# A change to a kernel

A Trainium2 kernel in Tile for eight cores. Each change is traced through the code before it is run; then its result is given, and at the end why.

## The inputs

From the reference program:

~~~python
kernel_name = 'mk_seq_postln_d1_jaxref_r8_ca8631'
~~~

The reference program's inputs, by name, type and shape, before any split over the cores:

~~~text
L0_attn_inputs: bfloat16 [32, 256, 128]
L0_attn_Wq: bfloat16 [128, 64]
L0_attn_Wk: bfloat16 [128, 64]
L0_attn_Wg1: bfloat16 [128, 16]
L0_attn_Wg2: bfloat16 [16, 64]
L0_attn_Wv: bfloat16 [128, 128]
L0_attn_Wg: bfloat16 [128, 128]
L0_attn_bg: bfloat16 [128]
L0_attn_Wo: bfloat16 [128, 128]
L0_ffn_gate_w: bfloat16 [8, 128]
L0_ffn_w1: bfloat16 [8, 128, 512]
L0_ffn_w2: bfloat16 [8, 512, 128]
~~~

## The kernel

This version passes the check below. Lines that stand in the diff are not repeated here, as marked.

~~~python
import concourse.bass as bass
from concourse import mybir
# ... lines 3 to 11 stand in the diff
H = 16
DK = 4
DV = 8
E = 8
F = 512
EPS = 1e-5
def input_shard_spec():
    return {"L0_attn_inputs": (("core_a", "core_b", "hbm"), None, None)}
def kernel(tc, ins, outs):
    nc = tc.nc
    x_d = ins["L0_attn_inputs"]
    out_d = outs[0]
    V, S, G, T = nc.vector, nc.scalar, nc.gpsimd, nc.tensor
# ... lines 25 to 312 stand in the diff
            nc.sync.dma_start(out=ov[b], in_=every[b][:])
~~~

## The check

Each version is built for the chip and then run in the instruction-level simulator with its race detector on. The run must end, and the outputs must be finite and agree with the reference within bounds. A version can fail by a data race, a semaphore race, a deadlock, NaN or inf, wrong values, a read of memory that it has not written, or a refusal by the build. The simulator fills memory that was never written with NaN and refuses most reads of bytes that still belong to an earlier tile. Tile gives a tile its slot at its first write; tiles of one tag take their slots in the order in which the code first writes them, while other ready work may be reordered; a deadlock over slots is found when the kernel is built.

## Change 1, to the kernel above

~~~diff
--- before.py
+++ after.py
@@ -3,9 +3,11 @@
 BF = mybir.dt.bfloat16
 F32 = mybir.dt.float32
 I32 = mybir.dt.int32
+U32 = mybir.dt.uint32
 ALU = mybir.AluOpType
 ACTF = mybir.ActivationFunctionType
 AX = mybir.AxisListType
+ET = mybir.EngineType
 B = 4
 L = 256
 D = 128
@@ -25,288 +27,495 @@
     with tc.sbuf_pool(name="const", bufs=1) as cp, \
          tc.sbuf_pool(name="work", bufs=2) as wp, \
          tc.psum_pool(name="ps", bufs=2) as pp:
+        fins = [cp.tile([128, 2, D], BF, name=f"fin{b}") for b in range(B)]
+        every = [cp.tile([128, 8, 2 * D], BF, name=f"every{b}") for b in range(B)]
+        def load(name, shape, src):
+            t = cp.tile(shape, BF, name=name)
+            nc.sync.dma_start(out=t[:], in_=src)
+            return t
         x_sb = cp.tile([128, B, 2, D], BF, name="x_sb")
         xv = x_d.rearrange("b (p i) d -> p b i d", i=2)
-        nc.sync.dma_start(out=x_sb[:, 0:2], in_=xv[:, 0:2])
-        wg1_sb = cp.tile([128, 16], BF, name="wg1_sb")
-        S.dma_start(out=wg1_sb[:], in_=ins["L0_attn_Wg1"][:, :])
-        wg2_sb = cp.tile([16, 64], BF, name="wg2_sb")
-        S.dma_start(out=wg2_sb[:], in_=ins["L0_attn_Wg2"][:, :])
+        wg1_sb = load("wg1_sb", [128, 16], ins["L0_attn_Wg1"][:, :])
+        nc.sync.dma_start(out=x_sb[:, 0:1], in_=xv[:, 0:1])
+        wg2_sb = load("wg2_sb", [16, 64], ins["L0_attn_Wg2"][:, :])
         wkv_sb = cp.tile([128, 192], BF, name="wkv_sb")
         nc.sync.dma_start(out=wkv_sb[:, 0:64], in_=ins["L0_attn_Wk"][:, :])
-        S.dma_start(out=wkv_sb[:, 64:192], in_=ins["L0_attn_Wv"][:, :])
-        wq_sb = cp.tile([128, 64], BF, name="wq_sb")
-        nc.sync.dma_start(out=wq_sb[:], in_=ins["L0_attn_Wq"][:, :])
+        nc.sync.dma_start(out=wkv_sb[:, 64:192], in_=ins["L0_attn_Wv"][:, :])
+        nc.sync.dma_start(out=x_sb[:, 1:2], in_=xv[:, 1:2])
+        wq_sb = load("wq_sb", [128, 64], ins["L0_attn_Wq"][:, :])
         nc.sync.dma_start(out=x_sb[:, 2:4], in_=xv[:, 2:4])
-        wg_sb = cp.tile([128, 128], BF, name="wg_sb")
-        nc.sync.dma_start(out=wg_sb[:], in_=ins["L0_attn_Wg"][:, :])
-        bg_sb = cp.tile([128, 2, 128], BF, name="bg_sb")
-        wo_sb = cp.tile([128, 128], BF, name="wo_sb")
-        nc.sync.dma_start(out=wo_sb[:], in_=ins["L0_attn_Wo"][:, :])
-        gw_sb = cp.tile([8, 128], BF, name="gw_sb")
-        nc.sync.dma_start(out=gw_sb[:], in_=ins["L0_ffn_gate_w"][:, :])
+        wg_sb = load("wg_sb", [128, 128], ins["L0_attn_Wg"][:, :])
+        bg_sb = cp.tile([128, 128], BF, name="bg_sb")
+        V.memset(bg_sb[:], 0.0)
+        nc.sync.dma_start(out=bg_sb[0:1, :], in_=ins["L0_attn_bg"][:].unsqueeze(0))
+        wo_sb = load("wo_sb", [128, 128], ins["L0_attn_Wo"][:, :])
+        gw_sb = load("gw_sb", [8, 128], ins["L0_ffn_gate_w"][:, :])
         w1_sb = cp.tile([128, E, F], BF, name="w1_sb")
         w2_sb = cp.tile([128, E, 4, D], BF, name="w2_sb")
         for e2 in range(4):
             es = slice(2 * e2, 2 * e2 + 2)
             nc.sync.dma_start(out=w1_sb[:, es], in_=ins["L0_ffn_w1"][es].rearrange("e d f -> d e f"))
             nc.sync.dma_start(out=w2_sb[:, es], in_=ins["L0_ffn_w2"][es].rearrange("e (p q) d -> p e q d", q=4))
+        xT = [cp.tile([128, L], BF, name=f"xT{b}") for b in range(B)]
+        kv = [cp.tile([128, 2, 192], BF, name=f"kv{b}") for b in range(B)]
+        kvp = [cp.tile([128, 2, 512], BF, name=f"kvp{b}") for b in range(B)]
+        q_sb = [cp.tile([128, 4, L], BF, name=f"q{b}") for b in range(B)]
+        g_sb = [cp.tile([128, 4, L], F32, name=f"g{b}") for b in range(B)]
+        st_sb = [cp.tile([128, 4, L], BF, name=f"st{b}") for b in range(B)]
+        gate = [cp.tile([128, 2, D], BF, name=f"gate{b}") for b in range(B)]
+        s_t = [cp.tile([128, L], BF, name=f"s{k}") for k in range(3)]
+        wf = cp.tile([128, 2, 128], BF, name="wf")
         ident = cp.tile([128, 128], BF, name="ident")
-        G.memset(ident[:], 0.0)
-        G.affine_select(out=ident[:], in_=ident[:], compare_op=ALU.not_equal, fill=1.0, base=0,
-                        pattern=[[-1, 128]], channel_multiplier=1)
-        exp_e = cp.tile([128, 512], BF, name="exp_e")
-        G.memset(exp_e[:], 1.0)
-        G.affine_select(out=exp_e[:], in_=exp_e[:], compare_op=ALU.is_ge, fill=0.0, base=0,
-                        pattern=[[1, 512]], channel_multiplier=-8)
-        G.affine_select(out=exp_e[:], in_=exp_e[:], compare_op=ALU.is_ge, fill=0.0, base=7,
-                        pattern=[[-1, 512]], channel_multiplier=8)
+        red = cp.tile([128, 32], BF, name="red")
         ones_sb = cp.tile([128, 128], BF, name="ones_sb")
-        G.memset(ones_sb[:], 1.0)
-        G.memset(bg_sb[:], 0.0)
-        for i in range(2):
-            S.dma_start(out=bg_sb[0:1, i], in_=ins["L0_attn_bg"][:].unsqueeze(0))
+        cen = cp.tile([128, 128], BF, name="cen")
         neghalf = cp.tile([128, 2], F32, name="neghalf")
-        G.memset(neghalf[:], -0.5)
         iota8 = cp.tile([128, 2, 8], F32, name="iota8")
-        G.iota(iota8[:], pattern=[[0, 2], [1, 8]], base=0, channel_multiplier=0,
-               allow_small_or_imprecise_dtypes=True)
-        rowi = cp.tile([128, 1], I32, name="rowi")
-        G.iota(rowi[:], pattern=[[0, 1]], base=0, channel_multiplier=1)
-        coli = cp.tile([128, 32], I32, name="coli")
-        G.iota(coli[:], pattern=[[1, 32]], base=0, channel_multiplier=0)
-        rh = cp.tile([128, 1], I32, name="rh")
-        V.tensor_scalar(rh[:], rowi[:], 5, None, op0=ALU.logical_shift_right)
-        rd = cp.tile([128, 1], I32, name="rd")
-        V.tensor_scalar(rd[:], rowi[:], 7, None, op0=ALU.bitwise_and)
-        chh = cp.tile([128, 32], I32, name="chh")
-        V.tensor_scalar(chh[:], coli[:], 3, None, op0=ALU.logical_shift_right)
-        cdd = cp.tile([128, 32], I32, name="cdd")
-        V.tensor_scalar(cdd[:], coli[:], 7, None, op0=ALU.bitwise_and)
-        mh = cp.tile([128, 32], F32, name="mh")
-        V.tensor_tensor(mh[:], chh[:], rh[:].to_broadcast([128, 32]), op=ALU.is_equal)
-        md = cp.tile([128, 32], F32, name="md")
-        V.tensor_tensor(md[:], cdd[:], rd[:].to_broadcast([128, 32]), op=ALU.is_equal)
-        red = cp.tile([128, 32], BF, name="red")
-        V.scalar_tensor_tensor(out=red[:], in0=md[:], scalar=0.125, in1=mh[:], op0=ALU.subtract, op1=ALU.mult)
-        wq_rep = cp.tile([128, 64, 8], BF, name="wq_rep")
-        V.tensor_copy(wq_rep[:], wq_sb[:].unsqueeze(2).to_broadcast([128, 64, 8]))
-        V.tensor_scalar_mul(wkv_sb[:, 0:64], wkv_sb[:, 0:64], 0.5)
-        wg1t_ps = pp.tile([16, 128], BF, name="wg1t_ps", tag="S")
-        T.transpose(wg1t_ps[:], wg1_sb[:], ident[:])
-        wg1t = cp.tile([16, 128], BF, name="wg1t")
-        V.tensor_copy(wg1t[:], wg1t_ps[:])
-        wf_ps = pp.tile([128, 64], F32, name="wf_ps", tag="S")
-        T.matmul(wf_ps[:], lhsT=wg1t[:], rhs=wg2_sb[:], start=True, stop=True)
-        wf = cp.tile([128, 2, 128], BF, name="wf")
-        V.memset(wf[:], 0.0)
-        V.tensor_copy(wf[:, 0, 0:64], wf_ps[:])
-        V.tensor_tensor(wf[:, 1, 0:64], wf_ps[:], wf[:, 0, 0:64], op=ALU.subtract)
-        def router_weights():
-            gsum = cp.tile([8, 1], F32, name="gsum")
-            V.reduce_sum(gsum[:], gw_sb[:], axis=AX.X)
-            V.tensor_scalar_mul(gsum[:], gsum[:], 1.0 / D)
-            gwc = cp.tile([8, 128], F32, name="gwc")
-            V.tensor_scalar(gwc[:], gw_sb[:], gsum[:], None, op0=ALU.subtract)
-            gwh = cp.tile([8, 2, 128], BF, name="gwh")
-            V.tensor_copy(gwh[:, 0], gwc[:])
-            V.tensor_tensor(gwh[:, 1], gwc[:], gwh[:, 0], op=ALU.subtract)
-            gt_ps = pp.tile([128, 2, 8], BF, name="gt_ps", tag="S")
+        eps_sb = cp.tile([128, 1], F32, name="eps_sb")
+        gt = cp.tile([128, 2, 8], BF, name="gt")
+        wog = cp.tile([128, 8], BF, name="wog")
+        SEQZ = {0: (0, 0), 1: (1, 0), 2: (2, 0), 3: (2, 1)}
+        def bank(shape, dt, name):
+            return pp.tile(shape, dt, name=name, tag="S", bufs=4)
+        def pair(shape, dt, name):
+            return pp.tile(shape, dt, name=name, tag="A", bufs=2)
+        def constants():
+            S.preload_act_table_set("natural_log_exp_and_others")
+            V.memset(ident[:], 0.0)
+            G.affine_select(out=ident[:], in_=ident[:], compare_op=ALU.not_equal, fill=1.0, base=0,
+                            pattern=[[-1, 128]], channel_multiplier=1)
+            rowi = cp.tile([128, 1], I32, name="rowi")
+            G.iota(rowi[:], pattern=[[0, 1]], base=0, channel_multiplier=1)
+            coli = cp.tile([128, 32], I32, name="coli")
+            G.iota(coli[:], pattern=[[1, 32]], base=0, channel_multiplier=0)
+            G.iota(iota8[:], pattern=[[0, 2], [1, 8]], base=0, channel_multiplier=0,
+                   allow_small_or_imprecise_dtypes=True)
+            V.memset(wf[:], 0.0)
+            for k in range(3):
+                V.memset(s_t[k][:, 0:1], -30000.0)
+            V.memset(ones_sb[:], 1.0)
+            V.memset(eps_sb[:], EPS)
+            V.memset(neghalf[:], -0.5)
+            rh = cp.tile([128, 1], I32, name="rh")
+            V.tensor_scalar(rh[:], rowi[:], 5, None, op0=ALU.logical_shift_right)
+            rd = cp.tile([128, 1], I32, name="rd")
+            V.tensor_scalar(rd[:], rowi[:], 7, None, op0=ALU.bitwise_and)
+            chh = cp.tile([128, 32], I32, name="chh")
+            V.tensor_scalar(chh[:], coli[:], 3, None, op0=ALU.logical_shift_right)
+            cdd = cp.tile([128, 32], I32, name="cdd")
+            V.tensor_scalar(cdd[:], coli[:], 7, None, op0=ALU.bitwise_and)
+            mh = cp.tile([128, 32], F32, name="mh")
+            V.tensor_tensor(mh[:], chh[:], rh[:].to_broadcast([128, 32]), op=ALU.is_equal)
+            md = cp.tile([128, 32], F32, name="md")
+            V.tensor_tensor(md[:], cdd[:], rd[:].to_broadcast([128, 32]), op=ALU.is_equal)
+            V.tensor_scalar(md[:], md[:], -0.125, 0.5, op0=ALU.add, op1=ALU.mult)
+            V.tensor_tensor(red[:], md[:], mh[:], op=ALU.mult)
+            G.tensor_scalar(cen[:], ident[:], 1.0, -1.0 / D, op0=ALU.mult, op1=ALU.add)
+        def rep(m, j):
+            return m[:, j * 16:(j + 1) * 16].unsqueeze(2).to_broadcast([128, 16, DV])
+        def xt(b, eng="V"):
+            ps = bank([128, 2, 128], BF, "xt_ps")
+            for i in range(2):
+                T.transpose(ps[:, i], x_sb[:, b, i], ident[:])
+            o = xT[b][:].rearrange("d (p i) -> d i p", i=2)
+            if eng == "V":
+                V.tensor_copy(o, ps[:])
+            else:
+                S.copy(o, ps[:])
+        def fused_gate_weight_a():
+            ps = bank([16, 128], BF, "wg1t_ps")
+            T.transpose(ps[:], wg1_sb[:], ident[:])
+            t = cp.tile([16, 128], BF, name="wg1t")
+            V.tensor_copy(t[:], ps[:])
+            return t
+        def fused_gate_weight_b(wg1t):
+            ps = bank([128, 64], F32, "wf_ps")
+            T.matmul(ps[:], lhsT=wg1t[:], rhs=wg2_sb[:], start=True, stop=True)
+            V.tensor_copy(wf[:, 0, 0:64], ps[:])
+            V.tensor_copy(wf[:, 1, 64:128], ps[:])
+        def z_mm(seqs):
+            ps = bank([128, L], F32, "z_ps")
+            for n, b in enumerate(seqs):
+                T.matmul(ps[:], lhsT=wf[:, n], rhs=xT[b][:], start=(n == 0), stop=(n == len(seqs) - 1))
+            return ps
+        ut = {}
+        def z_abs(k, z):
+            ut[k] = wp.tile([128, L], F32, name="u")
+            S.activation(ut[k][:], z[:], ACTF.Abs)
+        def z_exp(k):
+            S.activation(ut[k][:], ut[k][:], ACTF.Exp, scale=-1.0)
+        def z_ln(k):
+            S.activation(ut[k][:], ut[k][:], ACTF.Ln, bias=1.0)
+        def z_s(k, z):
+            V.scalar_tensor_tensor(out=s_t[k][:, 1:], in0=z[:, 1:], scalar=0.0, in1=ut[k][:, 1:],
+                                   op0=ALU.min, op1=ALU.subtract)
+        def kv_mm(b):
+            ps = bank([128, 2, 192], F32, "kv_ps")
+            for i in range(2):
+                T.matmul(ps[:, i], lhsT=xT[b][:, i * 128:(i + 1) * 128], rhs=wkv_sb[:], start=True, stop=True)
+            return ps
+        def kv_prod(eng, b, i, src):
+            kk = src[:, i, 0:64].rearrange("p (h k) -> p h k", k=DK).unsqueeze(3).to_broadcast([128, H, DK, DV])
+            vv = src[:, i, 64:192].rearrange("p (h v) -> p h v", v=DV).unsqueeze(2).to_broadcast([128, H, DK, DV])
+            eng.tensor_tensor(kvp[b][:, i].rearrange("p (h k v) -> p h k v", k=DK, v=DV), kk, vv, op=ALU.mult)
+        def kvt_new():
+            return bank([128, 4, L], BF, "kvt_ps")
+        def kvt_tr(ps, b, i):
+            for j in range(4):
+                T.transpose(ps[:, j, i * 128:(i + 1) * 128], kvp[b][:, i, j * 128:(j + 1) * 128], ident[:])
+        def ge_mm(ps, b, js):
+            k, half = SEQZ[b]
+            for j in js:
+                T.matmul(ps[:, j], lhsT=rep(ident[:, half * 64:half * 64 + 64], j), rhs=s_t[k][:], start=True, stop=True)
+        def g_exp(ps, b, lo, hi):
+            S.activation(g_sb[b][:, lo:hi], ps[:, lo:hi], ACTF.Exp, scale=1.0 / 16.0)
+        def q_mm(ps, b, js, off=0):
+            for j in js:
+                T.matmul(ps[:, j - off], lhsT=rep(wq_sb[:, :], j), rhs=xT[b][:], start=True, stop=True)
+        def scan(b, kvt, lo, hi):
+            f = lambda a: a[:, lo:hi].rearrange("p j t -> p (j t)")
+            V.tensor_tensor_scan(out=f(st_sb[b]), data0=f(g_sb[b]), data1=f(kvt), initial=0.0, op0=ALU.mult, op1=ALU.add)
+        def qs(eng, b, lo, hi):
+            eng.tensor_tensor(st_sb[b][:, lo:hi], st_sb[b][:, lo:hi], q_sb[b][:, lo:hi], op=ALU.mult)
+        def gate_mm(b):
+            ps = bank([128, 2, 128], F32, "g_ps")
+            T.matmul(ps[:], lhsT=ones_sb[:], rhs=bg_sb[:].unsqueeze(1).to_broadcast([128, 2, 128]), start=True, stop=False)
+            for i in range(2):
+                T.matmul(ps[:, i], lhsT=xT[b][:, i::2], rhs=wg_sb[:], start=False, stop=(i == 1))
+            return ps
+        def gate_silu(b):
+            S.activation(gate[b][:], gate_mm(b)[:], ACTF.Silu)
+        def router_weights_a():
+            ps = bank([128, 8], BF, "gwt_ps")
+            T.transpose(ps[:], gw_sb[:], ident[0:8, 0:8])
+            gwt = cp.tile([128, 8], BF, name="gwt")
+            V.tensor_copy(gwt[:], ps[:])
+            wt = bank([128, 128], BF, "wot_ps")
+            T.transpose(wt[:], wo_sb[:], ident[:])
+            wot = cp.tile([128, 128], BF, name="wot")
+            S.copy(wot[:], wt[:])
+            return gwt, wot
+        def router_weights_b(gwt):
+            ps = bank([128, 8], F32, "gtc_ps")
+            T.matmul(ps[:], lhsT=cen[:], rhs=gwt[:], start=True, stop=True)
+            V.tensor_copy(gt[:, 0], ps[:])
+            V.tensor_tensor(gt[:, 1], ps[:], gt[:, 0], op=ALU.subtract)
+        def router_weights_c(wot):
+            ps = bank([128, 8], F32, "wog_ps")
             for k in range(2):
-                T.transpose(gt_ps[:, k], gwh[:, k], ident[0:8, 0:8])
-            gt = cp.tile([128, 2, 8], BF, name="gt")
-            V.tensor_copy(gt[:], gt_ps[:])
-            wot_ps = pp.tile([128, 128], BF, name="wot_ps", tag="S")
-            T.transpose(wot_ps[:], wo_sb[:], ident[:])
-            wot = cp.tile([128, 128], BF, name="wot")
-            S.copy(wot[:], wot_ps[:])
-            wog_ps = pp.tile([128, 8], F32, name="wog_ps", tag="S")
-            for k in range(2):
-                T.matmul(wog_ps[:], lhsT=wot[:], rhs=gt[:, k], start=(k == 0), stop=(k == 1))
-            wog = cp.tile([128, 8], BF, name="wog")
-            V.tensor_copy(wog[:], wog_ps[:])
-            return gt, wog
-        xT = [cp.tile([128, L], BF, name=f"xT{b}") for b in range(B)]
-        s_sb = [cp.tile([128, L], BF, name=f"s{b}") for b in range(B)]
-        q_sb = [cp.tile([128, 4, L], BF, name=f"q{b}") for b in range(B)]
-        kvt = [cp.tile([128, 4, L], BF, name=f"kvt{b}") for b in range(B)]
-        g_sb = [cp.tile([128, 4, L], F32, name=f"g{b}") for b in range(B)]
-        gate = [cp.tile([128, 2, D], BF, name=f"gate{b}") for b in range(B)]
-        def front(b):
-            xt_ps = pp.tile([128, 2, 128], BF, name="xt_ps", tag="S")
-            for i in range(2):
-                T.transpose(xt_ps[:, i], x_sb[:, b, i], ident[:])
-            V.tensor_copy(xT[b][:].rearrange("d (p i) -> d i p", i=2), xt_ps[:])
-            z_ps = pp.tile([128, L], F32, name="z_ps", tag="S")
-            for k in range(2):
-                T.matmul(z_ps[:], lhsT=wf[:, k], rhs=xT[b][:], start=(k == 0), stop=(k == 1))
-            a = wp.tile([128, L], F32, name="a")
-            S.activation(a[:], z_ps[:], ACTF.Abs)
-            u = wp.tile([128, L], F32, name="u")
-            S.activation(u[:], a[:], ACTF.Exp, scale=-1.0)
-            S.activation(u[:], u[:], ACTF.Ln, bias=1.0)
-            V.scalar_tensor_tensor(out=s_sb[b][:], in0=z_ps[:], scalar=0.0, in1=u[:], op0=ALU.min, op1=ALU.subtract)
-            V.memset(s_sb[b][:, 0:1], -30000.0)
-            kv_ps = pp.tile([128, 2, 192], F32, name="kv_ps", tag="S")
-            for i in range(2):
-                T.matmul(kv_ps[:, i], lhsT=xT[b][:, i * 128:(i + 1) * 128], rhs=wkv_sb[:], start=True, stop=True)
-            kv = wp.tile([128, 2, 192], BF, name="kv")
-            S.copy(kv[:], kv_ps[:])
-            kvp = wp.tile([128, 2, 512], BF, name="kvp")
-            for i in range(2):
-                kk = kv[:, i, 0:64].rearrange("p (h k) -> p h k", k=DK).unsqueeze(3).to_broadcast([128, H, DK, DV])
-                vv = kv[:, i, 64:192].rearrange("p (h v) -> p h v", v=DV).unsqueeze(2).to_broadcast([128, H, DK, DV])
-                eng = V if b == 0 else G
-                eng.tensor_tensor(kvp[:, i].rearrange("p (h k v) -> p h k v", k=DK, v=DV), kk, vv, op=ALU.mult)
-            kvt_ps = pp.tile([128, 4, L], BF, name="kvt_ps", tag="S")
-            for j in range(4):
-                for i in range(2):
-                    T.transpose(kvt_ps[:, j, i * 128:(i + 1) * 128], kvp[:, i, j * 128:(j + 1) * 128], ident[:])
-            S.copy(kvt[b][:], kvt_ps[:])
-            ge_ps = pp.tile([128, 4, L], F32, name="ge_ps", tag="A")
-            for j in range(4):
-                T.matmul(ge_ps[:, j], lhsT=exp_e[:, j * 128:(j + 1) * 128], rhs=s_sb[b][:], start=True, stop=True)
-            S.activation(g_sb[b][:], ge_ps[:], ACTF.Exp, scale=1.0 / 16.0)
-            q_ps = pp.tile([128, 4, L], F32, name="q_ps", tag="A")
-            for j in range(4):
-                T.matmul(q_ps[:, j], lhsT=wq_rep[:].rearrange("p a c -> p (a c)")[:, j * 128:(j + 1) * 128], rhs=xT[b][:], start=True, stop=True)
-            S.copy(q_sb[b][:], q_ps[:])
-        def gates(b):
-            g_ps = pp.tile([128, 2, 128], F32, name="g_ps", tag="S")
-            T.matmul(g_ps[:], lhsT=ones_sb[:], rhs=bg_sb[:], start=True, stop=False)
-            for i in range(2):
-                T.matmul(g_ps[:, i], lhsT=xT[b][:, i::2], rhs=wg_sb[:], start=False, stop=(i == 1))
-            S.activation(gate[b][:], g_ps[:], ACTF.Silu)
-        def rsqrt_newton(out, v, shape, name):
-            iv = wp.tile(shape, I32, name=name + "_i")
-            V.tensor_scalar(iv[:], v.bitcast(I32), 1, None, op0=ALU.logical_shift_right)
-            y = wp.tile(shape, F32, name=name + "_y")
-            V.tensor_scalar(y[:].bitcast(I32), iv[:], -1, 1597463007, op0=ALU.mult, op1=ALU.add)
-            nh = wp.tile(shape, F32, name=name + "_n")
-            V.tensor_scalar_mul(nh[:], v, -0.5)
-            t = wp.tile(shape, F32, name=name + "_t")
-            for it in range(2):
-                V.tensor_tensor(t[:], y[:], y[:], op=ALU.mult)
-                V.tensor_tensor(t[:], t[:], nh[:], op=ALU.mult)
-                V.scalar_tensor_tensor(out=(out if it == 1 else y[:]), in0=t[:], scalar=1.5, in1=y[:],
-                                       op0=ALU.add, op1=ALU.mult)
-        def attn(b, gt, wog):
-            st = wp.tile([128, 4, L], BF, name="st")
-            V.tensor_tensor_scan(out=st[:].rearrange("p j t -> p (j t)"), data0=g_sb[b][:].rearrange("p j t -> p (j t)"),
-                                 data1=kvt[b][:].rearrange("p j t -> p (j t)"), initial=0.0, op0=ALU.mult, op1=ALU.add)
-            V.tensor_tensor(st[:], st[:], q_sb[b][:], op=ALU.mult)
-            o_ps = pp.tile([128, 2, D], F32, name="o_ps", tag="S")
+                T.matmul(ps[:], lhsT=wot[:], rhs=gt[:, k], start=(k == 0), stop=(k == 1))
+            V.tensor_copy(wog[:], ps[:])
+        X1, X1T, CW = {}, {}, {}
+        def rsqrt_act(out, v):
+            S.activation(out, v, ACTF.Ln, bias=eps_sb[:])
+            S.activation(out, out, ACTF.Exp, scale=-0.5)
+        def back(b):
+            first = b == 0
+            st = st_sb[b]
+            o_ps = bank([128, 2, D], F32, "o_ps")
             for i in range(2):
                 for j in range(4):
                     T.matmul(o_ps[:, i, j * 32:(j + 1) * 32], lhsT=st[:, j, i::2], rhs=red[:], start=True, stop=True)
+            of = o_ps[:].rearrange("p i d -> p (i d)")
             sq = wp.tile([128, 2 * D], F32, name="sq")
-            S.activation(sq[:], o_ps[:].rearrange("p i d -> p (i d)"), ACTF.Square, scale=float(DV) ** -0.5)
+            S.activation(sq[:], of, ACTF.Square, scale=float(DV) ** -0.5)
+            yield
             var = wp.tile([128, 32], F32, name="var")
             V.reduce_sum(var[:], sq[:].rearrange("p (h v) -> p h v", v=DV), axis=AX.X)
-            V.tensor_scalar_add(var[:], var[:], EPS)
             rs = wp.tile([128, 32], F32, name="rs")
-            rsqrt_newton(rs[:], var[:], [128, 32], "gn")
+            if first:
+                yield
+                rsqrt_act(rs[:], var[:])
+                yield
+            else:
+                V.tensor_scalar_add(var[:], var[:], EPS)
+                iv = wp.tile([128, 32], I32, name="iv")
+                yield
+                V.tensor_scalar(iv[:], var[:].bitcast(I32), 1, None, op0=ALU.logical_shift_right)
+                V.tensor_scalar(iv[:], iv[:], -1, 1597463007, op0=ALU.mult, op1=ALU.add)
+                yield
+                y = iv[:].bitcast(F32)
+                r = wp.tile([128, 32], F32, name="r")
+                V.tensor_tensor(r[:], y, y, op=ALU.mult)
+                V.tensor_tensor(r[:], r[:], var[:], op=ALU.mult)
+                t = wp.tile([128, 32], F32, name="t")
+                V.tensor_scalar(t[:], r[:], 0.375, -1.25, op0=ALU.mult, op1=ALU.add)
+                yield
+                V.tensor_tensor(t[:], t[:], r[:], op=ALU.mult)
+                V.scalar_tensor_tensor(out=rs[:], in0=t[:], scalar=1.875, in1=y, op0=ALU.add, op1=ALU.mult)
+            gr = wp.tile([128, 2 * D], BF, name="gr")
+            (V if first else G).tensor_tensor(
+                gr[:].rearrange("p (h v) -> p h v", v=DV), gate[b][:].rearrange("p i (h v) -> p (i h) v", v=DV),
+                rs[:].unsqueeze(2).to_broadcast([128, 32, DV]), op=ALU.mult)
+            if not first:
+                yield
             on = wp.tile([128, 2 * D], BF, name="on")
-            V.tensor_tensor(on[:].rearrange("p (h v) -> p h v", v=DV), o_ps[:].rearrange("p i (h v) -> p (i h) v", v=DV),
-                            rs[:].unsqueeze(2).to_broadcast([128, 32, DV]), op=ALU.mult)
-            V.tensor_tensor(on[:], on[:], gate[b][:].rearrange("p i d -> p (i d)"), op=ALU.mult)
-            ot_ps = pp.tile([128, 2, 128], BF, name="ot_ps", tag="S")
+            V.tensor_tensor(on[:], of, gr[:], op=ALU.mult)
+            ot_ps = bank([128, 2, 128], BF, "ot_ps")
             for i in range(2):
                 T.transpose(ot_ps[:, i], on[:, i * 128:(i + 1) * 128], ident[:])
             ot = wp.tile([128, 2, 128], BF, name="ot")
             S.copy(ot[:], ot_ps[:])
-            r_ps = pp.tile([128, 2, D], F32, name="r_ps", tag="S")
-            for i in range(2):
-                T.matmul(r_ps[:, i], lhsT=ot[:, i], rhs=wo_sb[:], start=True, stop=True)
-            lg_ps = pp.tile([128, 2, 8], F32, name="lg_ps", tag="S")
-            for i in range(2):
-                T.matmul(lg_ps[:, i], lhsT=xT[b][:, i::2], rhs=gt[:, 0], start=True, stop=False)
-                T.matmul(lg_ps[:, i], lhsT=xT[b][:, i::2], rhs=gt[:, 1], start=False, stop=False)
-                T.matmul(lg_ps[:, i], lhsT=ot[:, i], rhs=wog[:], start=False, stop=True)
-            r = wp.tile([128, 2, D], F32, name="r")
-            V.tensor_tensor(r[:], r_ps[:], x_sb[:, b], op=ALU.add)
-            mv, rstd = ln_stats(r, "l1")
+            yield
+            r_ps = bank([128, 2, 136], F32, "r_ps")
+            for i in range(2):
+                T.matmul(r_ps[:, i, 0:128], lhsT=xT[b][:, i::2], rhs=ident[:], start=True, stop=False)
+                T.matmul(r_ps[:, i, 0:128], lhsT=ot[:, i], rhs=wo_sb[:], start=False, stop=True)
+            for i in range(2):
+                T.matmul(r_ps[:, i, 128:136], lhsT=xT[b][:, i::2], rhs=gt[:, 0], start=True, stop=False)
+                T.matmul(r_ps[:, i, 128:136], lhsT=xT[b][:, i::2], rhs=gt[:, 1], start=False, stop=False)
+                T.matmul(r_ps[:, i, 128:136], lhsT=ot[:, i], rhs=wog[:], start=False, stop=True)
+            bs = wp.tile([128, 2, 6], F32, name="bs")
+            mv = wp.tile([128, 2, 2], F32, name="mv")
+            for i in range(2):
+                V.bn_stats(bs[:, i], r_ps[:, i, 0:128])
+            for i in range(2):
+                V.bn_aggr(mv[:, i], bs[:, i])
+            rstd = wp.tile([128, 2], F32, name="rstd")
+            if first:
+                rsqrt_act(rstd[:].unsqueeze(2), mv[:, :, 1:2])
+                S.preload_act_table_set("silu_and_others")
+            else:
+                ve = wp.tile([128, 2], F32, name="ve")
+                V.tensor_scalar_add(ve[:].unsqueeze(2), mv[:, :, 1:2], EPS)
+                G.tensor_tensor(rstd[:], ve[:], neghalf[:], op=ALU.pow)
+            lg = wp.tile([128, 2, 8], F32, name="lg")
+            V.tensor_copy(lg[:], r_ps[:, :, 128:136])
+            mx = wp.tile([128, 2, 8], F32, name="mx")
+            ix = wp.tile([128, 2, 8], U32, name="ix")
+            for i in range(2):
+                V.max(mx[:, i], lg[:, i])
+            for i in range(2):
+                V.max_index(ix[:, i], mx[:, i], lg[:, i])
+            yield
             x1 = wp.tile([128, 2, D], BF, name="x1", bufs=3)
             for i in range(2):
-                V.tensor_scalar(x1[:, i], r[:, i], mv[:, i, 0:1], rstd[:, i:i + 1], op0=ALU.subtract, op1=ALU.mult)
-            x1t_ps = pp.tile([128, 2, 128], BF, name="x1t_ps", tag="S")
+                V.tensor_scalar(x1[:, i], r_ps[:, i, 0:128], mv[:, i, 0:1], rstd[:, i:i + 1], op0=ALU.subtract, op1=ALU.mult)
+            x1t_ps = bank([128, 2, 128], BF, "x1t_ps")
             for i in range(2):
                 T.transpose(x1t_ps[:, i], x1[:, i], ident[:])
             x1t = wp.tile([128, 2, 128], BF, name="x1t")
+            X1[b], X1T[b] = x1, x1t
             V.tensor_copy(x1t[:], x1t_ps[:])
-            lg = wp.tile([128, 2, 8], F32, name="lg")
-            V.tensor_copy(lg[:], lg_ps[:])
-            mx = wp.tile([128, 2, 8], F32, name="mx")
-            ix = wp.tile([128, 2, 8], mybir.dt.uint32, name="ix")
-            for i in range(2):
-                V.max(mx[:, i], lg[:, i])
-                V.max_index(ix[:, i], mx[:, i], lg[:, i])
+            yield
             dl = wp.tile([128, 2, 1], F32, name="dl")
-            V.tensor_tensor(dl[:], mx[:, :, 0:1], mx[:, :, 1:2], op=ALU.subtract)
-            V.tensor_tensor(dl[:], dl[:], rstd[:].unsqueeze(2), op=ALU.mult)
+            G.tensor_tensor(dl[:], mx[:, :, 0:1], mx[:, :, 1:2], op=ALU.subtract)
+            G.tensor_tensor(dl[:], dl[:], rstd[:].unsqueeze(2), op=ALU.mult)
             th = wp.tile([128, 2, 1], F32, name="th")
             S.activation(th[:], dl[:], ACTF.Tanh, scale=0.5)
+            yield
             w01 = wp.tile([128, 2, 2], F32, name="w01")
-            V.tensor_scalar(w01[:, :, 0:1], th[:], 0.5, 0.5, op0=ALU.mult, op1=ALU.add)
-            V.tensor_scalar(w01[:, :, 1:2], th[:], -0.5, 0.5, op0=ALU.mult, op1=ALU.add)
+            G.tensor_scalar(w01[:, :, 0:1], th[:], 0.5, 0.5, op0=ALU.mult, op1=ALU.add)
+            G.tensor_scalar(w01[:, :, 1:2], th[:], -0.5, 0.5, op0=ALU.mult, op1=ALU.add)
             c0 = wp.tile([128, 2, 8], F32, name="c0")
             c1 = wp.tile([128, 2, 8], F32, name="c1")
             for k, c in enumerate((c0, c1)):
                 V.tensor_tensor(c[:], iota8[:], ix[:, :, k:k + 1].to_broadcast([128, 2, 8]), op=ALU.is_equal)
-                V.tensor_tensor(c[:], c[:], w01[:, :, k:k + 1].to_broadcast([128, 2, 8]), op=ALU.mult)
-            cw = wp.tile([128, 2, 8], F32, name="cw", bufs=3)
-            V.tensor_tensor(cw[:], c0[:], c1[:], op=ALU.add)
-            return x1, x1t, cw
-        def ln_stats(r, name):
-            bs = wp.tile([128, 2, 6], F32, name=name + "_bs")
-            mv = wp.tile([128, 2, 2], F32, name=name + "_mv")
-            for i in range(2):
-                V.bn_stats(bs[:, i], r[:, i])
+                G.tensor_tensor(c[:], c[:], w01[:, :, k:k + 1].to_broadcast([128, 2, 8]), op=ALU.mult)
+            CW[b] = wp.tile([128, 2, 8], F32, name="cw", bufs=3)
+            G.tensor_tensor(CW[b][:], c0[:], c1[:], op=ALU.add)
+            yield
+        def late_scan(b):
+            kvt = kvt_new()
+            kvt_tr(kvt, b, 0)
+            kvt_tr(kvt, b, 1)
+            yield
+            for h in range(2):
+                qp = bank([128, 2, L], F32, "qh_ps")
+                q_mm(qp, b, (2 * h, 2 * h + 1), off=2 * h)
+                scan(b, kvt, 2 * h, 2 * h + 1)
+                S.copy(q_sb[b][:, 2 * h:2 * h + 2], qp[:])
+                yield
+                scan(b, kvt, 2 * h + 1, 2 * h + 2)
+                qs(G, b, 2 * h, 2 * h + 2)
+                yield
+        def gate_gen(b):
+            gate_silu(b)
+            yield
+        HB, ACC, YP = {}, {}, {}
+        def w1(u):
+            b, e = divmod(u, E)
+            HB[u] = pair([128, 4, L], F32, "h_ps")
+            for q in range(4):
+                T.matmul(HB[u][:, q], lhsT=w1_sb[:, e, q::4], rhs=X1T[b][:].rearrange("p i t -> p (i t)"),
+                         start=True, stop=True)
+        def silu(u):
+            h = wp.tile([128, 4, L], BF, name="h", bufs=3)
+            S.activation(h[:], HB[u][:], ACTF.Silu)
+            HB[u] = h
+        def w2(u):
+            b, e = divmod(u, E)
+            h = HB.pop(u)
+            if e % 2 == 0:
+                YP[b] = bank([128, 2, 2, D], F32, "y_ps")
+            for i in range(2):
+                for q in range(4):
+                    T.matmul(YP[b][:, e % 2, i], lhsT=h[:, q, i * 128:(i + 1) * 128], rhs=w2_sb[:, e, q],
+                             start=(q == 0), stop=(q == 3))
+        def combine(u):
+            b, e = divmod(u, E)
+            if e == 0:
+                ACC[b] = wp.tile([128, 2, D], F32, name="acc")
+            acc = ACC[b]
+            if u >= B * E - 2:
+                for i in range(2):
+                    V.scalar_tensor_tensor(out=acc[:, i], in0=YP[b][:, e % 2, i], scalar=CW[b][:, i, e:e + 1], in1=acc[:, i],
+                                           op0=ALU.mult, op1=ALU.add)
+            elif e % 2 == 1:
+                ty = wp.tile([128, 2, 2, D], BF, name="ty", bufs=3)
+                V.tensor_tensor(ty[:], YP[b][:],
+                                CW[b][:, :, e - 1:e + 1].rearrange("p i a -> p a i").unsqueeze(3).to_broadcast([128, 2, 2, D]),
+                                op=ALU.mult)
+                for k in range(2):
+                    G.tensor_tensor(acc[:], (X1[b] if e == 1 and k == 0 else acc)[:], ty[:, k], op=ALU.add)
+        def ln2(b):
+            last = b == B - 1
+            acc = ACC[b]
+            bs = wp.tile([128, 2, 6], F32, name="bs2")
+            mv = wp.tile([128, 2, 2], F32, name="mv2")
+            for i in range(2):
+                V.bn_stats(bs[:, i], acc[:, i])
+            for i in range(2):
                 V.bn_aggr(mv[:, i], bs[:, i])
-            ve = wp.tile([128, 2], F32, name=name + "_ve")
+            ve = wp.tile([128, 2], F32, name="ve2")
             V.tensor_scalar_add(ve[:].unsqueeze(2), mv[:, :, 1:2], EPS)
-            rstd = wp.tile([128, 2], F32, name=name + "_rs")
+            rstd = wp.tile([128, 2], F32, name="rstd2")
             G.tensor_tensor(rstd[:], ve[:], neghalf[:], op=ALU.pow)
-            return mv, rstd
-        def moe(b, x1, x1t, cw, fin):
-            acc = wp.tile([128, 2, D], F32, name="acc")
-            for e in range(E):
-                h_ps = pp.tile([128, 4, L], F32, name="h_ps", tag="A")
-                for q in range(4):
-                    T.matmul(h_ps[:, q], lhsT=w1_sb[:, e, q::4], rhs=x1t[:].rearrange("p i t -> p (i t)"),
-                             start=True, stop=True)
-                h = wp.tile([128, 4, L], BF, name="h", bufs=3)
-                S.activation(h[:], h_ps[:], ACTF.Silu)
-                y_ps = pp.tile([128, 2, D], F32, name="y_ps", tag="Y")
-                for i in range(2):
-                    for q in range(4):
-                        T.matmul(y_ps[:, i], lhsT=h[:, q, i * 128:(i + 1) * 128], rhs=w2_sb[:, e, q],
-                                 start=(q == 0), stop=(q == 3))
-                for i in range(2):
-                    V.scalar_tensor_tensor(out=acc[:, i], in0=y_ps[:, i], scalar=cw[:, i, e:e + 1],
-                                           in1=(x1[:, i] if e == 0 else acc[:, i]), op0=ALU.mult, op1=ALU.add)
-            mv, rstd = ln_stats(acc, "l2")
-            for i in range(2):
-                V.tensor_scalar(fin[:, i], acc[:, i], mv[:, i, 0:1], rstd[:, i:i + 1], op0=ALU.subtract, op1=ALU.mult)
-        fins = [cp.tile([128, 2, D], BF, name=f"fin{b}") for b in range(B)]
-        every = [cp.tile([128, 8, 2 * D], BF, name=f"every{b}") for b in range(B)]
-        for b in range(B):
-            front(b)
-        gt, wog = router_weights()
-        for b in range(B):
-            gates(b)
-        st = {}
-        st[0] = attn(0, gt, wog)
-        for b in range(B):
-            if b + 1 < B:
-                st[b + 1] = attn(b + 1, gt, wog)
-            moe(b, *st[b], fins[b])
+            for i in range(2):
+                (V if last else G).tensor_scalar(fins[b][:, i], acc[:, i], mv[:, i, 0:1], rstd[:, i:i + 1],
+                                                 op0=ALU.subtract, op1=ALU.mult)
         ov = out_d.rearrange("(r b) (p i) d -> b p r (i d)", b=B, i=2)
         with tc.collective(replica_groups=[list(range(8))], shared_outs=[e[:] for e in every], sems=B) as cc:
             incs = []
-            for b in range(B):
+            def send(b):
                 incs.append(cc.remote_dma_broadcast_einops(every[b][:], fins[b][:].rearrange("p i d -> p (i d)"),
                                                            remote_sem=cc.sems[b], repeat="R p f -> S p R f"))
+            with tc.manual_schedule(engines={ET.PE, ET.Activation, ET.DVE, ET.Pool}):
+                constants()
+                wg1t = fused_gate_weight_a()
+                xt(0)
+                fused_gate_weight_b(wg1t)
+                z0 = z_mm([0])
+                z_abs(0, z0)
+                kv0 = kv_mm(0)
+                S.copy(kv[0][:], kv0[:])
+                z_exp(0)
+                z_ln(0)
+                kv_prod(V, 0, 0, kv[0])
+                kv_prod(G, 0, 1, kv[0])
+                kvt = {0: kvt_new()}
+                kvt_tr(kvt[0], 0, 0)
+                xt(1)
+                z1 = z_mm([1])
+                z_s(0, z0)
+                z_abs(1, z1)
+                z_exp(1)
+                ge = pair([128, 4, L], F32, "ge_ps")
+                ge_mm(ge, 0, (0, 1))
+                kvt_tr(kvt[0], 0, 1)
+                ge_mm(ge, 0, (2, 3))
+                qp = pair([128, 4, L], F32, "q_ps")
+                q_mm(qp, 0, range(4))
+                gp = gate_mm(0)
+                gn = wp.tile([128, 2, D], F32, name="gn", bufs=1)
+                V.tensor_scalar(gn[:], gp[:], -80.0, None, op0=ALU.max)
+                g_exp(ge, 0, 0, 1)
+                scan(0, kvt[0], 0, 1)
+                g_exp(ge, 0, 1, 2)
+                scan(0, kvt[0], 1, 2)
+                z_ln(1)
+                z_s(1, z1)
+                g_exp(ge, 0, 2, 3)
+                S.copy(q_sb[0][:, 0:2], qp[:, 0:2])
+                scan(0, kvt[0], 2, 3)
+                g_exp(ge, 0, 3, 4)
+                S.copy(q_sb[0][:, 2:4], qp[:, 2:4])
+                qs(V, 0, 0, 2)
+                kv1 = kv_mm(1)
+                S.copy(kv[1][:], kv1[:])
+                for i in range(2):
+                    kv_prod(G, 1, i, kv[1])
+                scan(0, kvt[0], 3, 4)
+                qs(V, 0, 2, 4)
+                ge = pair([128, 4, L], F32, "ge_ps")
+                ge_mm(ge, 1, range(4))
+                kvt[1] = kvt_new()
+                kvt_tr(kvt[1], 1, 0)
+                kvt_tr(kvt[1], 1, 1)
+                S.activation(gn[:], gn[:], ACTF.Exp, scale=-1.0)
+                S.activation(gn[:], gn[:], ACTF.Ln, bias=1.0)
+                S.activation(gn[:], gn[:], ACTF.Exp, scale=-1.0)
+                V.tensor_tensor(gate[0][:], gn[:], gp[:], op=ALU.mult)
+                for b in (2, 3):
+                    xt(b)
+                bk = back(0)
+                next(bk)
+                g_exp(ge, 1, 0, 4)
+                z23 = z_mm([2, 3])
+                next(bk)
+                scan(1, kvt[1], 0, 1)
+                next(bk)
+                gwt, wot = router_weights_a()
+                router_weights_b(gwt)
+                router_weights_c(wot)
+                z_abs(2, z23)
+                z_exp(2)
+                next(bk)
+                z_ln(2)
+                scan(1, kvt[1], 1, 2)
+                z_s(2, z23)
+                for b in (2, 3):
+                    kvb = kv_mm(b)
+                    S.copy(kv[b][:], kvb[:])
+                    for i in range(2):
+                        kv_prod(G, b, i, kv[b])
+                ge2 = pair([128, 4, L], F32, "ge_ps")
+                ge_mm(ge2, 2, range(4))
+                g_exp(ge2, 2, 0, 4)
+                ge3 = pair([128, 4, L], F32, "ge_ps")
+                ge_mm(ge3, 3, range(4))
+                g_exp(ge3, 3, 0, 4)
+                next(bk)
+                scan(1, kvt[1], 2, 3)
+                qp1 = pair([128, 4, L], F32, "q_ps")
+                q_mm(qp1, 1, range(4))
+                next(bk)
+                scan(1, kvt[1], 3, 4)
+                w1(0)
+                next(bk)
+                silu(0)
+                S.copy(q_sb[1][:], qp1[:])
+                qs(V, 1, 0, 4)
+                next(bk)
+                gate_silu(1)
+                gens = {"b1": back(1), "b2": back(2), "b3": back(3), "s2": late_scan(2), "s3": late_scan(3),
+                        "g2": gate_gen(2), "g3": gate_gen(3)}
+                plan = {}
+                def put(name, *slots):
+                    for s in slots:
+                        plan.setdefault(s, []).append(name)
+                put("b1", 0, 1, 1, 2, 2, 3, 4, 5, 6, 7)
+                put("s2", 0, 2, 3, 4, 5)
+                put("g2", 6)
+                put("b2", 7, 8, 9, 9, 10, 10, 11, 12, 13, 14)
+                put("s3", 8, 10, 11, 12, 13)
+                put("g3", 14)
+                put("b3", 15, 16, 17, 17, 18, 18, 19, 20, 21, 22)
+                U = B * E
+                for u in range(U):
+                    if u + 1 < U:
+                        w1(u + 1)
+                    w2(u)
+                    if u + 1 < U:
+                        silu(u + 1)
+                    combine(u)
+                    for name in plan.get(u, []):
+                        next(gens[name], None)
+                    if u % E == 1 and u > E:
+                        ln2(u // E - 1)
+                        send(u // E - 1)
+                ln2(B - 1)
+                send(B - 1)
             for b in range(B):
                 cc.wait_inc(cc.sems[b], incs[b], acquire=[every[b][:]])
         for b in range(B):
~~~

### Trace

1. Hunks.
 - Header: adds `U32` and `ET`.
 - Loads: all on `nc.sync`. `x_sb` arrives in three pieces, `bg_sb` shrinks to [128,128], and `fins` and `every` are declared first.
 - Constants: `exp_e`, `wq_rep` and the wkv scaling go; `cen`, `eps_sb`, `s_t[0..2]` and a block-wise `wf` come.
 - PSUM tags: `S` with bufs=4 and `A` with bufs=2; `Y` goes.
 - Stages become small functions and generators (`back`, `late_scan`, `gate_gen`), issued under `tc.manual_schedule` for PE, ACT, DVE and Pool.
 - MoE: `y_ps` holds two experts, and the combine moves partly to Pool.
 - `send(b)` moves into the loop.

2. PSUM space. The largest `S` tiles are `kvt_ps` (4*256*2 = 2048 B), `y_ps` (2*2*128*4 = 2048 B) and `qh_ps` (2*256*4 = 2048 B), one bank each. `A` tiles are 4*256*4 = 4096 B, two banks. 4*1 + 2*2 = 8 banks, exactly the memory. Each matmul output stays inside one bank: `ps[:, j]` is 1 KiB, two per bank.

3. SBUF. `every` 16 KiB, `w1`/`w2` 16, `g` 16, `q` 8, `st` 8, `kvp` 8, `kv` 3, `fins`, `gate`, `xT` 2 each; `wp` adds a few tens. This is far below about 208 KiB.

4. Could the fixed engine order deadlock over `S` in the prologue? Live tiles in emission order:
 - At `z_mm([1])`: `z0` and `kvt[0]`. `z_s(0, z0)` comes later in the code, but two slots are free. Even a wait on `z0` would close, since that `z_s` needs only `z_ln(0)` and earlier DVE work.
 - At `kv_mm(1)`: `kvt[0]` and `gp`.
 - At `z23`: `kvt[1]`, still needed by `scan(1, kvt[1], 3, 4)`, and `o_ps`; the two `xt` tiles have emitted copies.

5. A strictly rotating slot would put `z23` (15th `S` tile) on `kvt[1]` (11th), whose last scan follows `z_s(2, z23)` on DVE: a cycle. Slots, however, come from a free pool at first write, so `z23` takes a freed one.
 The tightest point is `router_weights_a`: `kvt[1]`, `o_ps`, `z23` and `gwt_ps` make four. `wot_ps` follows the emitted `V.tensor_copy(gwt[:], ps[:])`; `gtc_ps` follows `S.copy(wot[:], wt[:])`. Every needed release is emitted before the allocation that needs it.

6. `S` in the loop.
 - u=0: `y`, `o_ps`(1), `kvt`(2): three.
 - u=2: new `y`, `o_ps`, `kvt`, then `qh_ps`: four, and `S.copy` frees the last.
 - u=3: `on` is emitted before `ot_ps`, freeing `o_ps`.
 - u=4: `y`, `r_ps`, `kvt`, `qh_ps`: four, `ot_ps` already copied.
 - u=5: the second `y` half is combined before `x1t_ps`.
 - u=10: `on` frees `o_ps` before `ot_ps`; `y`, `kvt`(3) and `qh_ps` remain.
 - u=12: `y`, `kvt`(3); `r_ps` is freed by the two `x1` operations, then `x1t_ps` and `qh_ps`.
 - u=14: `y` and `g_ps`; u=31: `y` only.
 Four is never exceeded.

7. Tag `A`: ge0, q0, ge1, ge2, ge3, q1, h0, h1. `w1(0)` takes a slot beside `qp1`; `w1(1)` needs `silu(0)` or `S.copy(q_sb[1][:], qp1[:])`, both emitted before the loop. Afterwards `silu(u)` precedes `w1(u+2)`. No cycle appears.

8. Do the generators reach their products in time? `back(0)` has 8 yields and 8 `next(bk)`; `X1T[0]` is set at the sixth, before `w1(0)`. Later ones have 10 yields and 10 plan entries.
 - b=1: eighth at u=5, `CW` at 7; `w1(8)` is at u=7.
 - b=2: u=12 and 14; `w1(16)` is at 15.
 - b=3: u=20 and 22; `w1(24)` is at 23.
 `late_scan` has five yields, finishing at 5 and 13, before `back` at 7 and 15. `gate_gen` lands at 6 and 14, before `gr`.

9. The decay path. `wf` has the 64 columns at 0:64 for n=0 and 64:128 for n=1, other columns zero. `z_mm([2,3])` therefore stacks sequence 2 on rows 0-63 and 3 on 64-127, as `SEQZ` says. The unused half for 0 and 1 is z=0, u=ln 2, finite, and identity zeros remove it. Column 0 is the memset -30000 and `z_s` writes only `1:`, so g=0 at t=0 and `initial=0.0` per block is exact. `rep` gives output 8c+v the row half*64+16j+c, matching `kvp` head-key order.

10. Lost scale: `wkv_sb` is no longer halved, but `md` becomes (md-0.125)*0.5, restoring it. The dropped `x_sb` add is replaced by `xT[b][:, i::2]` against `ident`, giving token 2p+i. `cen` = I - 1/128 is exact in bf16 and centres the router. The new polynomial 1.875 - 1.25r + 0.375r² is a third-order inverse square root; a 3.4% seed leaves about 1e-4.

11. Could NaN arise? `gn` is clamped at -80, so exp stays finite. `bg_sb` is memset before its row DMA, and all 128 rows are defined. `x_sb` pieces 0, 1 and 2:4 cover it. Nothing reads unwritten bytes.

12. PSUM bits. In `r_ps` and `y_ps` each group finishes before another `start=True` clears the bank, and the Trainium skill's PSUM page says bits are cleared, not data. `gate_mm` starts once over both halves. For u=30, DVE reads half 0 before `w2(31)` writes half 1 in that bank; Tile serialises same-bank pairs of two engines within a tensor.

13. Operands. Every Pool operand is SBUF: `ty`, `acc`, `gr`, `kvp`, `st`. DVE operations take at most one PSUM input (`kvt`, `of`, `YP`, `gp`). The zero-step stationary in `rep` is one partition dim plus element steps, which an operand can encode. The Trainium skill does not say more about repeated weight columns.

14. `acc` has 2 slots: acc(2) is first written at u=17, after `ln2(0)` at u=9. `x1t`(2) at u=12 follows the last `w1` of b=0. `send(b)` reads `fins[b]` after `ln2(b)`, with its own `cc.sems[b]`, waited on by `cc.wait_inc` with `acquire=[every[b][:]]`.

15. Accuracy: the gate weight loses its low bf16 half and `ty` is bf16. Both are about 2^-9 relative, and the decay exponent is divided by 16. A changed top-2 choice is the residual risk.

16. Weighing: no certain fault was found. The riskiest new access is the `z23` bank beside the long-lived `kvt[1]`; it closes because the `xt` copies have already freed slots. The forecast is a pass, with doubt left for numerical bounds and a builder rule on `rep`.

Verdict before the run: it passes the check (chance of passing: 79 in 100).

### Result

The version was refused by the build.

~~~text
AssertionError: matmul: the stationary operand (lhsT) lowers to [[128, 128], [1, 16], [0, 8]], which must be a [K, M] pattern with exactly one free dimension (got 3 dims including the partition dim); slice or rearrange lhsT so its free dims merge (the compiler back end: "RHS AP can only have one free dimension")
~~~

## Trying a fix

The build refuses a stationary operand of pattern [[128, 128], [1, 16], [0, 8]]: 128 partitions, 16 columns of step 1, and each repeated 8 times with step 0. That is `rep`, whose `unsqueeze(2).to_broadcast([128, 16, DV])` feeds `lhsT`. Steps 1 and 0 cannot merge, so two free dimensions remain where one is allowed. The row of 128 elements fits `ident`, so the named matmul is one of `ge_mm`; `q_mm` makes the same slip on the 64-column `wq_sb`. The change set this off by deleting `exp_e` and `wq_rep`, which held the repeated columns in memory. The repair can supply repeated columns stored contiguously, so that 16 by 8 merges into 128. Two tiles filled once serve every sequence and leave the matmuls as they are; `bg_sb` is broadcast only as moving operand.

~~~diff
--- before.py
+++ after.py
@@ -67,4 +67,6 @@
         wf = cp.tile([128, 2, 128], BF, name="wf")
         ident = cp.tile([128, 128], BF, name="ident")
+        id_rep = cp.tile([128, 128, DV], BF, name="id_rep")
+        wq_rep = cp.tile([128, 64, DV], BF, name="wq_rep")
         red = cp.tile([128, 32], BF, name="red")
         ones_sb = cp.tile([128, 128], BF, name="ones_sb")
@@ -112,6 +114,7 @@
             V.tensor_tensor(red[:], md[:], mh[:], op=ALU.mult)
             G.tensor_scalar(cen[:], ident[:], 1.0, -1.0 / D, op0=ALU.mult, op1=ALU.add)
+            V.tensor_copy(id_rep[:], ident[:].unsqueeze(2).to_broadcast([128, 128, DV]))
         def rep(m, j):
-            return m[:, j * 16:(j + 1) * 16].unsqueeze(2).to_broadcast([128, 16, DV])
+            return m[:, j * 16:(j + 1) * 16].rearrange("p c v -> p (c v)")
         def xt(b, eng="V"):
             ps = bank([128, 2, 128], BF, "xt_ps")
@@ -167,10 +170,10 @@
             k, half = SEQZ[b]
             for j in js:
-                T.matmul(ps[:, j], lhsT=rep(ident[:, half * 64:half * 64 + 64], j), rhs=s_t[k][:], start=True, stop=True)
+                T.matmul(ps[:, j], lhsT=rep(id_rep[:, half * 64:half * 64 + 64], j), rhs=s_t[k][:], start=True, stop=True)
         def g_exp(ps, b, lo, hi):
             S.activation(g_sb[b][:, lo:hi], ps[:, lo:hi], ACTF.Exp, scale=1.0 / 16.0)
         def q_mm(ps, b, js, off=0):
             for j in js:
-                T.matmul(ps[:, j - off], lhsT=rep(wq_sb[:, :], j), rhs=xT[b][:], start=True, stop=True)
+                T.matmul(ps[:, j - off], lhsT=rep(wq_rep[:], j), rhs=xT[b][:], start=True, stop=True)
         def scan(b, kvt, lo, hi):
             f = lambda a: a[:, lo:hi].rearrange("p j t -> p (j t)")
@@ -415,4 +418,5 @@
                 kvt_tr(kvt[0], 0, 1)
                 ge_mm(ge, 0, (2, 3))
+                V.tensor_copy(wq_rep[:], wq_sb[:].unsqueeze(2).to_broadcast([128, 64, DV]))
                 qp = pair([128, 4, L], F32, "q_ps")
                 q_mm(qp, 0, range(4))
~~~

Each stationary slice is now 16 columns of 8 stored copies, which merge into [1, 128], with the same column order and exact bf16 copies. The tiles add 2 KiB and 1 KiB per partition of SBUF and no PSUM. Both copies precede their first matmul in the fixed DVE order and wait only on Pool's `affine_select` or a load, so no cycle arises. The refusal came early, so a later one may show, chiefly at the broadcast moving operand in `gate_mm`, or a numerical bound. Chance of passing: 77 in 100.

The patched version passed the check.

The run confirms that stored copies with one free dimension pass the build and the numerical bounds; the patched version was not run on a chip. The patch cures the fault rather than quieting the check, since `lhsT` now has another layout with the same values. It gives up the copy-free `rep` and spends two DVE copies and 3 KiB of SBUF per partition. The `id_rep` copy could go to Pool instead, which already writes `cen` from `ident`.

## Why change 1 failed

The deciding rule comes from the build's message: the stationary operand of a matmul must be a [K, M] pattern with exactly one free dimension. A later dimension that cannot merge with the one before it breaks the rule, whatever values it would read.

Before the change, the repeats were in memory: `wq_rep` was filled by a copy and `exp_e` by a memset and two selects. The `lhsT` of each matmul into `ge_ps` and `q_ps` took 128 contiguous columns, `j * 128:(j + 1) * 128`, of such a tile.

On a chip. The build refuses this version, so no program exists and nothing reaches a chip.

The trace in hindsight. Step 13 went wrong. It said of `rep` that "The zero-step stationary in `rep` is one partition dim plus element steps, which an operand can encode", taking the general form of an operand as enough for `lhsT`. Step 16 then left "a builder rule on `rep`" as residual doubt.

The printed code gave the hint. The tiles that the diff deletes, `wq_rep` and `exp_e`, had no other use in the shown code than to hold repeated columns for `lhsT`. Every other `lhsT`, such as `xT[b][:, i::2]`, `w1_sb[:, e, q::4]`, `wf[:, n]` or `st[:, j, i::2]`, has a single free step. The other broadcasts appear only as `rhs` or on other engines.

Step 9 used `rep` for its row order without asking about its shape. That order holds: the patched version stores the columns in the same order and passes.

To carry over. When a change replaces a materialised matmul weight by a broadcast view, write out the lowered [step, count] list of `lhsT` and check that its free dims merge into one; a repeat of step 0 inside a step of 1 does not.
